# A change to a kernel

A Trainium2 kernel in raw Bass. Each change is traced through the code before it is run; then its result is given, and at the end why.

## The inputs

From the reference program:

~~~python
kernel_name = 'mk_macaron_d2_jaxref_r4_fb6e44'
~~~

The reference program's inputs, by name, type and shape:

~~~text
L0_attn_x: float32 [4, 1024, 256]
L0_attn_W_attn: float32 [768, 256]
L0_attn_W_proj: float32 [256, 256]
L0_ffn_kernel: float32 [256, 256]
L0_ffn_bias: float32 [256]
L0_ffn_a: float32 [256, 16]
L0_ffn_b: float32 [16, 256]
L1_attn_W_qkv: float32 [768, 256]
L1_attn_W_out: float32 [256, 256]
L1_attn_b_out: float32 [256]
L1_ffn_r1_w: float32 [128, 262]
L1_ffn_r1_b: float32 [128]
L1_ffn_r2_w: float32 [32, 128]
L1_ffn_w_up: float32 [32, 1024, 256]
L1_ffn_w_down: float32 [32, 256, 512]
L1_ffn_a_up: float32 [16, 256, 256]
L1_ffn_a_down: float32 [16, 256, 128]
~~~

## The kernel

This version passes the check below. Parts that the changes do not touch are left out, as marked.

~~~python
import collections
import itertools
from contextlib import ExitStack
import concourse.bass as bass
from concourse import mybir
ALU = mybir.AluOpType
ACT = mybir.ActivationFunctionType
F32 = mybir.dt.float32
BF16 = mybir.dt.bfloat16
I32 = mybir.dt.int32
AX_X = mybir.AxisListType.X
RMAX = bass.bass_isa.ReduceOp.max
P = 128
BATCH, SEQ, C = 4, 1024, 256
TOKENS = BATCH * SEQ
TILES = TOKENS // P
# ... lines 17 to 23 left out
class Stage:
    def __init__(self, nc, name):
        self.nc, self.name, self.ctx, self.sems = nc, name, ExitStack(), []
    def sb(self, name, shape, dt=F32):
        return self.ctx.enter_context(self.nc.sbuf_tensor(f"{self.name}_{name}", shape, dt))
    def sem(self, name):
        self.sems.append(self.nc.alloc_semaphore(name=f"{self.name}_{name}"))
        return self.sems[-1]
# ... lines 32 to 35 left out
class Chain:
    def __init__(self, eng, sem):
        self.eng, self.sem, self.base, self.n = eng, sem, 0, 0
    def link(self, ins):
        ins.then_inc(self.sem, 1)
        self.n += 1
        self.eng.wait_ge(self.sem, self.base + self.n)
    def enter(self, turn, per):
        self.outer, self.per = self.base + self.n, per
        self.base, self.n = turn * per + self.outer, 0
    def leave(self, turns):
        assert self.n == self.per, (self.n, self.per)
        self.base, self.n = self.outer + turns * self.per, 0
# ... lines 49 to 59 left out
    chain.link(nc.vector.scalar_tensor_tensor(out=tmp, in0=tmp, scalar=0.25, in1=tmp, op0=ALU.mult, op1=ALU.mult))
# ... lines 61 to 76 left out
def first_ffn(nc, s, o, w_dram, b_dram, a_dram, lora_b_dram, x_dram):
    st = Stage(nc, "ffn1")
    sb, sem = st.sb, st.sem
# ... lines 80 to 97 left out
    full, taken = banks.full, banks.taken
# ... lines 99 to 108 left out
    with nc.Block(no_gpsimd_drain=True) as block:
        @block.sync
        def _(sp):
# ... lines 112 to 116 left out
            for g in range(1, GROUPS):
                sp.dma_start(s.x[:, GT * g:GT * g + GT, :], x_view[g]).then_inc(x_in[g], 16)
                if g == 1:
                    sp.dma_start(bias_raw[:], b_dram.rearrange("(o c) -> o c", o=1).broadcast_to([P, C])).then_inc(bias_in, 16)
        @block.gpsimd
        def _(pool):
# ... lines 123 to 126 left out
            nc.gpsimd.affine_select(out=s.ident[:], in_=s.ident[:], compare_op=ALU.not_equal, fill=1.0,
                                    base=0, pattern=[[-1, P]], channel_multiplier=1).then_inc(ident_made, 1)
            chain.link(nc.gpsimd.memset(mask_f[:], 0.0))
            for level in range(7):
                n, size, at = 64 >> level, 4 << level, P - (P >> level)
                for half in range(2):
                    v = mask_f[:, half * P + at:half * P + at + n]
                    chain.link(nc.gpsimd.affine_select(out=v, in_=v, compare_op=ALU.is_ge, fill=MASKED,
                                                       base=half * P - size + 1, pattern=[[-size, n]],
                                                       channel_multiplier=1))
            for half in range(2):
                v = mask_f[:, half * P + P - 1:half * P + P]
                nc.gpsimd.affine_select(out=v, in_=v, compare_op=ALU.is_ge, fill=MASKED, base=half * P - 2 * P + 1,
                                        pattern=[[0, 1]], channel_multiplier=1).then_inc(mask_made, 1)
# ... lines 141 to 146 left out
            chain.link(nc.gpsimd.affine_select(out=o.tail_count[:, BT - 1:BT], in_=o.tail_count[:, BT - 1:BT],
                                               compare_op=ALU.is_ge, fill=2.0, base=P - 2, pattern=[[0, 1]],
                                               channel_multiplier=-1))
            chain.link(nc.gpsimd.affine_select(out=o.head_sum[:], in_=o.head_sum[:], compare_op=ALU.is_ge, fill=0.0,
                                               base=0, pattern=[[-HD, HEADS // CC]], channel_multiplier=1))
            chain.link(nc.gpsimd.affine_select(out=o.head_sum[:], in_=o.head_sum[:], compare_op=ALU.is_ge, fill=0.0,
                                               base=HD - 1, pattern=[[HD, HEADS // CC]], channel_multiplier=-1))
# ... lines 154 to 166 left out
            def bias(g):
# ... lines 168 to 170 left out
                nc.gpsimd.tensor_tensor(xg, xg, s.ffn_bias[:].rearrange("p (o c) -> p o c", o=1)
                                        .broadcast_to([P, GT, C]), ALU.add).then_inc(biased, 1)
# ... lines 173 to 184 left out
        def _(v):
# ... lines 186 to 214 left out
            nc.vector.tensor_copy(top_row[:], top[:].broadcast_to([1, P])).then_inc(top_made, 1)
# ... lines 216 to 258 left out
        def _(pe):
# ... lines 260 to 297 left out
        def _(act):
# ... lines 299 to 333 left out
HEADS, HD = 16, 16
QUAD = 4
# ... lines 336 to 347 left out
        self.bank, self.n, self.per = bank, n, per
# ... lines 349 to 352 left out
class Banks:
    def __init__(self, st):
        self.full = [st.sem(f"bank{b}_full") for b in range(8)]
        self.taken = [st.sem(f"bank{b}_taken") for b in range(8)]
        self.per = [0] * 8
    def start(self, eng):
        for count in self.full + self.taken:
            eng.sem_inc(count, 1)
# ... lines 361 to 371 left out
    sb = o.st.sb
# ... lines 373 to 387 left out
    at = (b * SC + j) * n
    return o.v_aug[:, at:at + n].rearrange("p (h d) -> p h d", d=HD + 1)
def load_quad(sp, o, n, k_hat, q_hat, landed):
    b, q = n // QUADS, n % QUADS
    rows = slice(q * QUAD * HD, (q + 1) * QUAD * HD)
    for i, part in enumerate(K_PARTS):
        sp.dma_start(k_hat[i * HD:(i + 1) * HD], o.k_parts[b, part, rows].rearrange("(h d) t -> d h t", d=HD)).then_inc(landed, 16)
    for i, part in enumerate(Q_PARTS):
        sp.dma_start(q_hat[i * HD:(i + 1) * HD], o.q_parts[b, part, rows].rearrange("(h d) t -> d h t", d=HD)).then_inc(landed, 16)
def attention_front(nc, s, o, wqkv_dram):
    st = Stage(nc, "attnf")
    sb, sem = st.sb, st.sem
# ... lines 400 to 413 left out
    full, taken = banks.full, banks.taken
# ... lines 415 to 438 left out
        sem(n) for n in ("w_in", "dve", "pool_chain", "normed", "tails_made", "sets_made"))
# ... lines 440 to 443 left out
    with nc.Block(no_gpsimd_drain=True) as block:
        @block.sync
        def _(sp):
            banks.start(sp)
            sp.dma_start(w[:], wqkv_dram.rearrange("(k p) f -> p k f", p=P)).then_inc(w_in, 16)
            for b in range(BATCH):
# ... lines 450 to 457 left out
                last = u_vt[b, BT // 2 - 1]
# ... lines 459 to 470 left out
        def _(pool):
# ... lines 472 to 487 left out
        def _(v):
# ... lines 489 to 520 left out
            def split(b, x, uses, parts, out_sem, done):
# ... lines 522 to 526 left out
                nc.vector.tensor_copy(parts[:, 0], x).then_inc(done, 1)
                v.wait_ge(done, NPART * b + 1)
                chain.link(nc.vector.tensor_tensor(r, x, parts[:, 0], ALU.subtract))
                nc.vector.tensor_copy(parts[:, 1], r).then_inc(done, 1)
                v.wait_ge(done, NPART * b + 2)
                nc.vector.tensor_tensor(parts[:, 2], r, parts[:, 1], ALU.subtract).then_inc(done, 1)
                v.wait_ge(done, NPART * b + 3)
# ... lines 534 to 563 left out
        def _(pe):
# ... lines 565 to 620 left out
        def _(act):
# ... lines 622 to 659 left out
def attention_main(nc, s, o, wproj_dram, router_drams):
    st = Stage(nc, "attnm")
    sb, sem = st.sb, st.sem
# ... lines 663 to 675 left out
    on = tail_v
# ... lines 677 to 680 left out
    A_TILES = [(0, 1), (2, 3), (4,), (5,), (6,), (7,)]
# ... lines 682 to 684 left out
        at = {}
# ... lines 686 to 693 left out
        at = backs()
# ... lines 695 to 714 left out
    full, taken = banks.full, banks.taken
# ... lines 716 to 739 left out
        sem(n) for n in ("dve", "probs_used", "m_split", "tl_ready", "tail_exp", "weighted", "tailv_made", "on_made", "ones_made"))
# ... lines 741 to 744 left out
    with nc.Block(no_gpsimd_drain=True) as block:
        @block.sync
        def _(sp):
# ... lines 748 to 774 left out
        def _(pool):
# ... lines 776 to 793 left out
        def _(v):
            chain = Chain(v, dve)
            def highest(n, h, t):
                u, tiles = u_a[n, h, t], A_TILES[t]
# ... lines 798 to 823 left out
            def weigh(b):
                z = b % 2
                v.wait_ge(tail_exp, b + 1)
                nc.vector.tensor_tensor(tail_p[:, z], tail_p[:, z], o.tail_count[:].rearrange("p (t o) -> p t o", o=1)
                                        .broadcast_to([P, BT, HEADS]), ALU.mult).then_inc(weighted, 1)
# ... lines 829 to 870 left out
        def _(pe):
# ... lines 872 to 972 left out
        def _(act):
# ... lines 974 to 1024 left out
EXPERTS, INTER, GROUPS_A, A_INTER = 32, 512, 16, 128
CAP = int(1.25 * TOKENS / EXPERTS)
SLOTS = EXPERTS * CAP
SCALE_A = 0.05
HIDDEN = C // 2
STATS = 5
PAIRS = (INTER + A_INTER) // P
EQ = 4
# ... lines 1033 to 1039 stand in the diff
PARTS = P // HALF
PT = TILES // PARTS
COLS = PT * P
HIGH = [4 ** k for k in range(6, -1, -1)]
LOW = [4 ** k for k in range(7, -1, -1)]
ROUNDS = len(HIGH) + len(LOW)
FETCH = [(0, 4), (1, 2), (3,)]
TAIL = EQ
SIDE, HOTS = 4, 8
class RouterSetup:
    def __init__(self, st, s, drams):
        self.s, self.drams = s, drams
        self.loaded, self.pool_chain = st.sem("loaded"), st.sem("router_chain")
        self.mean_w = st.sb("mean_w", [P, HIDDEN])
        self.ints = st.sb("ints", [P, P], I32)
        self.mine = st.sb("mine", [P, P], F32)
    def load(self, sp):
        s, loaded, mean_w = self.s, self.loaded, self.mean_w
        r1_dram, r1s_dram, mean_dram, r1b_dram, r2_dram = self.drams
        sp.dma_start(s.r1[:], r1_dram.rearrange("(k p) h -> p k h", p=P)).then_inc(loaded, 16)
        sp.dma_start(s.r1s[:], r1s_dram).then_inc(loaded, 16)
        sp.dma_start(mean_w[:], mean_dram.rearrange("(o h) -> o h", o=1).broadcast_to([P, HIDDEN])).then_inc(loaded, 16)
        sp.dma_start(s.r1b[:], r1b_dram.rearrange("(h o) -> h o", o=1)).then_inc(loaded, 16)
        sp.dma_start(s.r2[:], r2_dram).then_inc(loaded, 16)
    def constants(self, nc, pool):
        s, ints, pool_chain = self.s, self.ints, self.pool_chain
        chain = Chain(pool, pool_chain)
        at = 0
        for out, pattern, base, step in ((s.e_down, [[-1, EXPERTS]], EXPERTS, 0),
                                         (s.tile_no, [[1, 2 * TILES]], 0, 0), (s.row_no, [[0, 1]], 1, 1)):
            n = pattern[0][1]
# ... lines 1071 to 1078 stand in the diff
        chain.link(nc.gpsimd.tensor_copy(s.same_e[:].rearrange("p (j e) -> p j e", e=HALF), self.mine[:, 0:HALF].rearrange(
            "p (o e) -> p o e", o=1).broadcast_to([P, PARTS, HALF])))
        chain.link(nc.gpsimd.tensor_copy(s.fold[:], s.ident[:, 0:VALUES * HALF]))
        for j in range(1, P // (VALUES * HALF)):
            chain.link(nc.gpsimd.tensor_tensor(s.fold[:], s.fold[:], s.ident[:, VALUES * HALF * j:VALUES * HALF * (j + 1)], ALU.add))
        chain.link(nc.gpsimd.iota(ints[:, 0:P], [[1, P]], base=1, channel_multiplier=0))
        chain.link(nc.gpsimd.tensor_copy(self.mine[:], ints[:, 0:P]))
# ... lines 1086 to 1091 left out
        chain.link(nc.gpsimd.iota(ints[:, at:at + 4], [[1, 4]], base=0, channel_multiplier=0))
        chain.link(nc.gpsimd.tensor_copy(s.tries_no[:], ints[:, at:at + 4]))
        chain.link(nc.gpsimd.memset(s.may_under[:, 0:1], float(CAP - TOKENS) / PARTS))
        chain.link(nc.gpsimd.memset(s.may_under[:, 1:2], float(2 * CAP - TOKENS - TOKENS // 2) / PARTS))
        chain.link(nc.gpsimd.memset(s.may_under[:, 2:3], float(2 * CAP - TOKENS) / PARTS))
        chain.link(nc.gpsimd.memset(s.limit[:, 0:1], float(TOKENS - CAP)))
        chain.link(nc.gpsimd.memset(s.limit[:, 1:3], float(TOKENS - 2 * CAP)))
    def fold_mean(self, nc, v):
        s, loaded, mean_w = self.s, self.loaded, self.mean_w
        v.wait_ge(loaded, 80)
# ... lines 1102 to 1104 left out
def alloc_moe(nc, s):
    sb = nc.alloc_sbuf_tensor
    s.r1 = sb("r1", [P, CC, HIDDEN], F32)
    s.r1s = sb("r1s", [STATS, HIDDEN], F32)
    s.r1b = sb("r1b", [HIDDEN, 1], F32)
    s.r2 = sb("r2", [HIDDEN, EXPERTS], F32)
# ... lines 1111 to 1117 stand in the diff
    s.twice_b = sb("twice_b", [P, P], BF16)
    s.half = sb("half", [P, TILES], F32)
    s.tiny = sb("tiny", [P, 1], F32)
    s.tries_no = sb("tries_no", [P, 4], F32)
    s.may_under = sb("may_under", [P, 3], F32)
    s.limit = sb("limit", [P, 3], F32)
    s.fold = sb("fold", [P, VALUES * HALF], F32)
    s.xn_rows = nc.dram_tensor("xn_rows", (TOKENS, ROW), F32, kind="Internal").ap()
    s.x_sum = nc.dram_tensor("x_sum", (TOKENS + SPARE, C), F32, kind="Internal").ap()
class Moe:
    def __init__(self, nc, s, name, up_dram, down_dram, aup_dram, adown_dram, out=None):
# ... lines 1129 to 1138 left out
        self.of_pick = st.sb("of_pick", [P, QUADS_E, ST_TILES, 2])
        self.gather_i = st.sb("gather_i", [P, SLOT_TILES], I32)
        self.scatter_i = st.sb("scatter_i", [P, QUADS_E * 2 * ST_TILES], I32)
        self.up_in, self.down_in = ([st.sem(f"{n}_in{k}") for k in range(EQ)] for n in ("up", "down"))
        self.a_up_in, self.a_down_in = ([st.sem(f"a_{n}_in{k}") for k in range(EQ // 2)] for n in ("up", "down"))
        self.x_kept = st.sem("x_kept")
        self.total = s.x_sum if out is None else out
    def make_choices(self, nc, s):
# ... lines 1147 to 1151 left out
        self.choices = [Choice(nc, s, self, 0)]
        self.choices.append(Choice(nc, s, self, 1, self.choices[0]))
        self.xg = st.sb("xg", [P, 2, ST_TILES, ROW])
        self.x_in = [[st.sem(f"x_in{q}_{i}") for i in range(len(FETCH))] for q in range(2)]
        self.rows = s.xn_rows
    def gather(self, pool, quad):
        q = quad % 2
        for i, tiles in enumerate(FETCH):
            for k in tiles:
                at = quad * ST_TILES + k
                pool.indirect_dma_start(self.xg[:, q, k, :], None, self.rows,
                                        bass.IndirectOffsetOnAxis(ap=self.gather_i[:, at:at + 1], axis=0),
                                        bounds_check=TOKENS - 1, oob_is_err=True).then_inc(self.x_in[q][i], 16)
    def load_up(self, sp, e, k):
        sp.dma_start(self.w_up[k][:], self.drams[0][bass.ds(e, 1)].rearrange("o p c j -> (o p) c j")).then_inc(self.up_in[k], 16)
    def load_down(self, sp, e, k):
        sp.dma_start(self.w_down[k][:], self.drams[1][bass.ds(e, 1)].rearrange("o p c j -> (o p) c j")).then_inc(self.down_in[k], 16)
    def load_a_up(self, sp, g, k):
        sp.dma_start(self.a_up[k][:], self.drams[2][bass.ds(g, 1)].rearrange("o p c j -> (o p) c j")).then_inc(self.a_up_in[k], 16)
    def load_a_down(self, sp, g, k):
        sp.dma_start(self.a_down[k][:], self.drams[3][bass.ds(g, 1)].rearrange("o p j -> (o p) j")).then_inc(self.a_down_in[k], 16)
class Choice:
    def __init__(self, nc, s, m, half, earlier=None):
        self.nc, self.s, self.m, self.half = nc, s, m, half
        st, name = m.st, f"c{half}_"
        def sb(n, shape, dt=F32):
            return st.sb(name + n, shape, dt)
        self.score, self.above = sb("score", [P, COLS]), sb("above", [P, COLS])
        if earlier is None:
# ... lines 1181 to 1187 left out
        self.steps, self.level, self.quota, self.one = (sb(n, [P, 1]) for n in ("steps", "level", "quota", "one"))
        self.count, self.base = sb("count", [P, 2]), sb("base", [P, 2])
        self.pos = sb("pos", [P, 2, TILES], BF16)
        self.by_place = sb("by_place", [P, CAP])
        self.quads = QUADS_E // 2
        self.tiles = SLOT_TILES // 2
# ... lines 1194 to 1200 stand in the diff
            st.sem(name + n) for n in (
                "scored", "score_turned", "score_copied", "halved", "high_made", "low_made", "tried", "parted", "counted", "signed",
                "totaled", "tied", "offset", "placed", "place_turned", "pos_made", "valued", "hot_made", "slotted", "copied", "listed",
                "rows_known", "slots_made", "dve"))
        self.bank, self.score_bank = 4, 6 + half
    def of_half(self, rows):
        return rows[:, :, HALF * self.half:HALF * (self.half + 1)]
    def bind(self, v):
        self.chain = Chain(v, self.dve)
    def scores(self, v, missed, prob, groups=range(PT)):
        for g in groups:
            tiles = slice(g, TILES, PT)
            self.nc.vector.scalar_tensor_tensor(
                out=self.above[:, g * P:(g + 1) * P].rearrange("p (j e) -> p j e", e=HALF), in0=self.of_half(missed)[:, tiles],
                scalar=4.0, in1=self.of_half(prob)[:, tiles], op0=ALU.mult, op1=ALU.add).then_inc(self.scored, 1)
    def halves(self, v):
        nc = self.nc
        v.wait_ge(self.score_copied, 1)
        bits = self.score[:].bitcast(I32)
        nc.vector.memset(self.one[:], 1.0)
        nc.vector.tensor_scalar(self.n_above[:].bitcast(I32), bits, 16, None, ALU.arith_shift_right).then_inc(self.halved, 1)
        nc.vector.tensor_scalar(self.n_equal[:].bitcast(I32), bits, 0xFFFF, None, ALU.bitwise_and).then_inc(self.halved, 1)
# ... lines 1223 to 1246 left out
    def decide(self, v, k, split):
# ... lines 1248 to 1254 left out
        nc.vector.scalar_tensor_tensor(out=self.tries[:], in0=self.steps[:].broadcast_to([P, 4]), scalar=float((HIGH + LOW)[k]),
                                       in1=self.ahead[:], op0=ALU.mult, op1=ALU.add).then_inc(self.tried, 1)
    def ties(self, v):
# ... lines 1258 to 1260 left out
        nc.vector.tensor_scalar(self.above[:], self.score[:], self.level[:], None, ALU.is_gt, ALU.add, accum_out=self.count[:, 0:1])
        nc.vector.tensor_scalar(self.equal[:], self.score[:], self.level[:], None, ALU.is_equal, ALU.add,
                                accum_out=self.count[:, 1:2]).then_inc(self.tied, 1)
    def scan(self, v, i):
        nc, s = self.nc, self.s
        if i == 0:
            v.wait_ge(self.offset, 1)
            nc.vector.tensor_scalar(self.quota[:], s.ps[:, self.bank, 4:5], -1.0, float(CAP), ALU.mult, ALU.add)
            self.chain.link(nc.vector.tensor_copy(self.base[:], s.ps[:, self.bank, 6:8]))
        ones = self.one[:].broadcast_to([P, COLS])
        out, of = ((self.n_above, self.above), (self.n_equal, self.equal))[i]
        self.chain.link(nc.vector.tensor_tensor_scan(out[:], ones, of[:], self.base[:, i:i + 1], ALU.mult, ALU.add))
# ... lines 1273 to 1292 left out
    def hots(self, v, n):
# ... lines 1294 to 1297 left out
        self.nc.vector.tensor_tensor(
            self.m.hot[:, i, t // SIDE:(t + HOTS) // SIDE], self.m.place_no[:].rearrange("p (o n) q -> p o n q", o=1).broadcast_to(shape),
            self.pos[:, i, t:t + HOTS].rearrange("p (b o q) -> p b o q", o=1, q=SIDE).broadcast_to(shape),
            ALU.is_equal).then_inc(self.hot_made, 1)
    def lists(self, v):
        nc, s, m, chain = self.nc, self.s, self.m, self.chain
        of_pick = m.of_pick[:, self.quads * self.half:self.quads * (self.half + 1)]
        gather_i = m.gather_i[:, self.tiles * self.half:self.tiles * (self.half + 1)]
        scatter_i = m.scatter_i[:, 2 * self.tiles * self.half:2 * self.tiles * (self.half + 1)]
        held, token, added, spare = self.held, self.token, self.added, self.spare
        v.wait_ge(self.listed, 1)
        by_quad = held[:].rearrange("p n (q k) -> p n q k", k=ST_TILES)
# ... lines 1310 to 1316 left out
        of_quad = token[:].rearrange("p (q k) -> p q k", k=ST_TILES)
        first, second = of_pick[:, :, :, 0], of_pick[:, :, :, 1]
        chain.link(nc.vector.scalar_tensor_tensor(out=token[:], in0=held[:, 0], scalar=float(P), in1=held[:, 1],
                                                  op0=ALU.mult, op1=ALU.add))
        chain.link(nc.vector.tensor_scalar(second, of_quad, float(TOKENS), None, ALU.is_gt))
        chain.link(nc.vector.scalar_tensor_tensor(out=of_quad, in0=second, scalar=-float(TOKENS), in1=of_quad,
                                                  op0=ALU.mult, op1=ALU.add))
        nc.vector.tensor_scalar(gather_i, token[:], -1.0, 0.0, ALU.add, ALU.max).then_inc(self.rows_known, 1)
# ... lines 1325 to 1339 stand in the diff
    def lows(self, pool):
        pool.wait_ge(self.halved, 2)
        self.nc.gpsimd.tensor_scalar(self.equal[:], self.n_equal[:].bitcast(I32), 0.5, None, ALU.add).then_inc(self.low_made, 1)
    def values(self, pool):
        nc, s, m = self.nc, self.s, self.m
        for i in range(2):
            mine, out = self.of_half(m.pick[i]), m.value[:, i, self.half]
            nc.gpsimd.tensor_tensor(out[:, :, 0:HALF], mine, s.tile_no[:, i * TILES:(i + 1) * TILES].rearrange(
                "p (t o) -> p t o", o=1).broadcast_to([P, TILES, HALF]), ALU.mult)
# ... lines 1349 to 1353 left out
    def highs(self, act):
        act.wait_ge(self.halved, 2)
        self.nc.scalar.activation(self.score[:], self.n_above[:].bitcast(I32), ACT.Copy, bias=0.5).then_inc(self.high_made, 1)
# ... lines 1357 to 1374 left out
    def total(self, pe, k, split):
# ... lines 1376 to 1394 left out
    def offsets(self, pe):
        nc, s = self.nc, self.s
        pe.wait_ge(self.tied, 1)
        nc.tensor.matmul(s.ps[:, self.bank, 4:5], s.same_e[:], self.count[:, 0:1], start=True, stop=True)
        nc.tensor.matmul(s.ps[:, self.bank, 6:8], s.before_e[:], self.count[:], start=True, stop=True).then_inc(self.offset, 1)
# ... lines 1400 to 1405 left out
    def table(self, pe, k):
        pe.wait_ge(self.pos_made, 2)
        pe.wait_ge(self.hot_made, k + 1)
        last = 2 * TILES - 1
        for n in range(k * HOTS, (k + 1) * HOTS):
            i, t = divmod(n, TILES)
            rows = slice(t % 4 * VALUES * HALF, (t % 4 + 1) * VALUES * HALF)
# ... lines 1413 to 1423 left out
class RouterFront:
    RING = 3
    def __init__(self, nc, st, s, m):
        self.nc, self.s, self.m = nc, s, m
        sb, sem = st.sb, st.sem
# ... lines 1429 to 1444 left out
        self.full, self.taken = banks.full, banks.taken
    def store(self, sp, g):
        sp.wait_ge(self.var_made, g + 1)
        sp.dma_start(self.total_view[g], self.s.x[:, GT * g:GT * g + GT, :]).then_inc(self.m.x_kept, 16)
        sp.wait_ge(self.normed, g + 1)
        sp.dma_start(self.rows_view[g], self.xn[:, g % self.RING]).then_inc(self.rows_out[g % self.RING], 16)
    def stored(self, sp):
# ... lines 1452 to 1485 left out
    def extremes(self, v, g):
# ... lines 1487 to 1489 left out
        rows = self.xn[:, g % self.RING]
# ... lines 1491 to 1507 left out
    def count(self, act, g, ks):
        act.wait_ge(self.near_made, g + 1)
        if g >= 3:
            act.wait_ge(self.full[self.u_s[g - 3].bank], self.u_s[g - 3].after(0))
        for k in ks:
            ins = self.nc.scalar.activation(self.size[:, g % 2, k, :], self.near[:, g % 2, k, :], ACT.Sign,
                                            accum_out=self.stat[:, g % 3, k, 4:5])
            if k == GT - 1:
                ins.then_inc(self.counted, 1)
# ... lines 1517 to 1559 left out
        for before in (self.u_x[g, 0], self.u_x[g, 1], self.u_s[g]):
# ... lines 1561 to 1577 left out
        elif what in ("turn_s", "hidden", "logits"):
            {"turn_s": self.u_s, "hidden": self.u_h, "logits": self.u_l}[what][g] = use()
class Picks:
    STEPS = 11
    def __init__(self, nc, s, m, chain, tiles):
        self.nc, self.s, self.m, self.chain, self.tiles = nc, s, m, chain, tiles
        self.key = m.key[:, tiles]
    def step(self, n, made=None):
        nc, m, tiles, key = self.nc, self.m, self.tiles, self.key
        prob, pick1, pick2 = (of[:, tiles] for of in (m.prob, *m.pick))
        many = tiles.stop - tiles.start
# ... lines 1589 to 1591 left out
        down = self.s.e_down[:].rearrange("p (o e) -> p o e", o=1).broadcast_to([P, many, EXPERTS])
# ... lines 1593 to 1618 left out
PICKED = slice(0, TILES - 2 * GT)
def ffn_router(nc, s, name, m):
# ... lines 1621 to 1625 left out
    sem = st.sem
# ... lines 1627 to 1629 left out
    full, taken = banks.full, banks.taken
# ... lines 1631 to 1644 left out
    with nc.Block(no_gpsimd_drain=True) as block:
        @block.sync
        def _(sp):
# ... lines 1648 to 1652 left out
        def _(pool):
            def bias(g):
                pool.wait_ge(normed, g + 1)
                xg = s.x[:, GT * g:GT * g + GT, :]
                nc.gpsimd.tensor_tensor(xg, xg, s.ffn_bias[:].rearrange("p (o c) -> p o c", o=1)
                                        .broadcast_to([P, GT, C]), ALU.add).then_inc(biased, 1)
# ... lines 1659 to 1671 left out
        def _(v):
# ... lines 1673 to 1700 left out
            for tiles, last in ((slice(0, 4 * GT), 3), (slice(4 * GT, PICKED.stop), GROUPS - 3)):
                picks = Picks(nc, s, m, chain, tiles)
                v.wait_ge(taken[r.u_l[last].bank], r.u_l[last].after(0))
# ... lines 1704 to 1706 left out
        def _(pe):
# ... lines 1708 to 1736 left out
        def _(act):
# ... lines 1738 to 1771 left out
def route(nc, s, st, m, room):
    sb, sem = st.sb, st.sem
    prob, (pick1, pick2) = m.prob, m.pick
    first, second = m.choices
    key, col, done, rest = m.key, m.col, PICKED, slice(PICKED.stop, TILES)
    share, ints = room[:, 0:TILES * (ROW - C)], room[:, TILES * (ROW - C):TILES * (ROW - C) + CAP].bitcast(I32)
# ... lines 1778 to 1780 left out
        sem(n) for n in ("dve", "exped", "zeroed", "shared", "shares_out", "cleared", "counted"))
    share_view = s.xn_rows[:, C:ROW].rearrange("(t p) i -> p t i", p=P)
    def sync(sp):
        for k in range(EQ):
            m.load_up(sp, k, k)
            if k == EQ - 1:
                sp.wait_ge(second.scored, PT)
# ... lines 1788 to 1796 left out
    def gpsimd(pool):
        nc.gpsimd.iota(ints[:], [[1, CAP]], base=1, channel_multiplier=0).then_inc(counted, 1)
# ... lines 1799 to 1809 left out
    def scalar(act):
        nc.scalar.activation(prob[:, done], key[:, done], ACT.Exp).then_inc(exped, 1)
# ... lines 1812 to 1833 left out
    def vector(v):
        chain = Chain(v, dve)
        first.bind(v)
        def per_expert(c):
            return c.rearrange("p (t o) -> p t o", o=1).broadcast_to([P, TILES, EXPERTS])
        total, exp2, m1, m2 = (col[:, i, :] for i in (1, 3, 5, 6))
        def missed(choice):
            nc.vector.scalar_tensor_tensor(out=choice.of_half(key), in0=choice.of_half(pick1), scalar=-1.0,
                                           in1=choice.of_half(pick2), op0=ALU.add, op1=ALU.add)
        def shares(choice):
            chain.link(nc.vector.tensor_tensor(choice.of_half(prob), choice.of_half(prob), total.rearrange(
                "p (t o) -> p t o", o=1).broadcast_to([P, TILES, HALF]), ALU.mult))
# ... lines 1846 to 1850 left out
        nc.vector.tensor_reduce(total[:, done], prob[:, done], AX_X, ALU.add)
        v.wait_ge(exped, 2)
        v.wait_ge(m.picked, 1)
        chain.link(nc.vector.tensor_reduce(total[:, rest], prob[:, rest], AX_X, ALU.add))
        chain.link(nc.vector.reciprocal(total, total))
# ... lines 1856 to 1858 left out
        def beside(k):
            if k == 3:
                missed(second)
            elif k == 4:
                shares(second)
            elif 5 <= k < 5 + PT:
                second.scores(v, key, prob, [k - 5])
            elif k == 9:
                v.wait_ge(exped, 3)
                nc.vector.tensor_scalar(m1, total, unit[:], None, ALU.mult)
                chain.link(nc.vector.tensor_tensor(m2, total, exp2, ALU.mult))
            elif k == 10:
                chain.link(nc.vector.tensor_tensor(total, m1, m2, ALU.add))
            elif k == 11:
                chain.link(nc.vector.reciprocal(total, total))
            elif k == 12:
                chain.link(nc.vector.tensor_scalar(total, total, 0.5, None, ALU.mult))
            elif k == 13:
                v.wait_ge(cleared, 1)
                nc.vector.tensor_tensor(share[:, :, 0], m1, total, ALU.mult)
                nc.vector.tensor_tensor(share[:, :, 1], m2, total, ALU.mult).then_inc(shared, 1)
# ... lines 1880 to 1897 left out
def experts(nc, s, st, m, y):
    sb, sem = st.sb, st.sem
    w_up, w_down, a_up, a_down = m.w_up, m.w_down, m.a_up, m.a_down
    up_in, down_in, a_up_in, a_down_in = m.up_in, m.down_in, m.a_up_in, m.a_down_in
    of_pick, scatter_i, total, x_kept, xg, x_in = m.of_pick, m.scatter_i, m.total, m.x_kept, m.xg, m.x_in
    QE = EQ * CAP
    TURNS = EXPERTS // (2 * EQ)
    picked = sb("picked", [P, 2, ST_TILES, 2])
    weight = sb("weight", [P, 2, ST_TILES])
    xgT = sb("xgT", [P, 2, CC, QE])
# ... lines 1908 to 1914 stand in the diff
    full, taken = banks.full, banks.taken
    ORDER = []
    for n in range(2 * EQ):
        if n == 0:
            ORDER += [("x", 0, 0)]
            for i in range(PAIRS):
# ... lines 1921 to 1927 stand in the diff
        if n % EQ == EQ - 1:
            ORDER += [("tails", n // EQ, None)]
        ORDER += [("down", n, None)]
    u_up, u_down, u_x, u_tails, ring, pairs = {}, {}, {}, {}, 0, 0
    for what, n, i in ORDER:
# ... lines 1933 to 1935 left out
        elif what == "down":
            u_down[n] = banks.use(5)
# ... lines 1938 to 1943 left out
    X_OF = [next(i for i, tiles in enumerate(FETCH) if k in tiles) for k in range(EQ)]
    late = m.choices[1]
# ... lines 1946 to 1950 left out
    def with_steps():
        orders, at = [], 0
        for t in range(TURNS // 2):
            order = []
            for what, n, i in ORDER:
                order.append((what, n, i))
                searching = at < len(STEPS) and STEPS[at][0] in ("halves", "decide")
                if what == "up" and i in (0, 3) or what == "down" and not searching:
# ... lines 1959 to 1965 left out
    def sync(sp):
        banks.start(sp)
        for q in range(2):
            sp.sem_inc(y_free[q], 1)
        def turn(t, last):
            def reached(u):
                value = u.after(t)
                return value if isinstance(t, int) else sp.to_reg(value)
            up = [reached(u_up[n, INTER // P - 1]) for n in range(2 * EQ)]
            a_up = [reached(u_up[n, PAIRS - 1]) for n in range(1, 2 * EQ, 2)]
            down = [reached(u_down[n]) for n in range(EQ - 1, 2 * EQ, EQ)]
            def next_up(n):
                if n < 2 * EQ and not (last and n >= EQ):
                    sp.wait_ge(full[u_up[n, INTER // P - 1].bank], up[n])
                    m.load_up(sp, t * 2 * EQ + n + EQ, n % EQ)
# ... lines 1981 to 1999 stand in the diff
            turn(t, False)
        turn(TURNS - 1, True)
    def gpsimd(pool):
        def gather(quad):
            q = quad % 2
            if quad >= 2:
                for i in range(len(FETCH)):
# ... lines 2007 to 2060 stand in the diff
            pe.wait_ge(x_in[q][i], 16 * len(tiles) * t + 16 * len(tiles))
            pe.wait_ge(taken[u.bank], u.before(t))
            for k, tile in enumerate(tiles):
                for c in range(CC):
                    at = (k * CC + c) * P
                    ins = nc.tensor.transpose(s.ps[:, u.bank, at:at + P], xg[:, q, tile, c * P:(c + 1) * P], s.ident[:])
# ... lines 2067 to 2088 left out
        def down(t, n):
            q, k, u = n // EQ, n % EQ, u_down[n]
# ... lines 2091 to 2098 left out
        def tails(t, q):
# ... lines 2100 to 2103 left out
            for i in range(PAIRS):
                last = u_up[EQ * q + EQ - 1, i]
                pe.wait_ge(taken[last.bank], last.after(t))
                for k in range(EQ):
                    rows = slice((CAP - P) * k, (CAP - P) * (k + 1))
                    ins = nc.tensor.matmul(s.ps[rows, u.bank, 0:C], h[:, HELD[EQ * q + k], i, P:CAP], down_weight(k, i),
                                           start=(i == 0), stop=(i == PAIRS - 1), skip_group_check=True)
            ins.then_inc(full[u.bank], 1)
        def choose(step, k):
            if step == "decide":
                late.total(pe, k, False)
            elif step == "scan" and k == 0:
                late.offsets(pe)
            elif step == "position" and k == 0:
                late.turn_places(pe)
            elif step == "hots" and k > 0:
                late.table(pe, k - 1)
            elif step == "table":
                late.table(pe, 2 * TILES // HOTS - 1)
            elif step == "lists":
                late.turn_table(pe)
# ... lines 2125 to 2140 left out
    def scalar(act):
# ... lines 2142 to 2145 left out
        def copy_x(t, q, i):
            u, tiles = u_x[q, i], FETCH[i]
# ... lines 2148 to 2156 left out
        def weigh(t, q, tile):
            u = u_tails[q] if tile == TAIL else u_down[EQ * q + tile]
            act.wait_ge(full[u.bank], u.after(t))
            if tile == 0:
                act.wait_ge(y_free[q], t + 1)
# ... lines 2162 to 2187 left out
    def vector(v):
        late.bind(v)
        def weights(t, q):
            for i, tiles in enumerate(FETCH):
                v.wait_ge(x_in[q][i], 16 * len(tiles) * t + 16 * len(tiles))
# ... lines 2193 to 2238 left out
def dispatch(nc, s, name, m):
# ... lines 2240 to 2242 left out
    with nc.Block(no_gpsimd_drain=True) as block:
        @block.sync
        def _(sp):
# ... lines 2246 to 2248 left out
        def _(pool):
# ... lines 2250 to 2252 left out
        def _(pe):
# ... lines 2254 to 2256 left out
        def _(act):
# ... lines 2258 to 2260 left out
        def _(v):
# ... lines 2262 to 2265 left out
def linear_router(nc, s, name, m, wqk_dram, wv_dram, wout_dram, bout_dram):
    st = Stage(nc, name)
    sb, sem = st.sb, st.sem
    RING = 4
# ... lines 2270 to 2284 left out
    full, taken = banks.full, banks.taken
    w_in, vo_in, var_made, rstd_made, dve, ones_made = (
        sem(n) for n in ("w_in", "vo_in", "var_made", "rstd_made", "dve", "ones_made"))
# ... lines 2288 to 2341 left out
    with nc.Block(no_gpsimd_drain=True) as block:
        @block.sync
        def _(sp):
            banks.start(sp)
            for g in range(GROUPS):
                sp.dma_start(s.x[:, GT * g:GT * g + GT, :], x_view[g]).then_inc(x_in[g], 16)
                if g == 1:
# ... lines 2349 to 2351 left out
                    sp.dma_start(bias[:], bout_dram.rearrange("(o c) -> o c", o=1).broadcast_to([P, C])).then_inc(w_in, 16)
# ... lines 2353 to 2356 left out
        def _(pool):
# ... lines 2358 to 2361 left out
            def add_bias(b):
                pool.wait_ge(normed, BG * b + BG)
                xb = s.x[:, b * BT:(b + 1) * BT, :]
                nc.gpsimd.tensor_tensor(xb, xb, bias[:].rearrange("p (o c) -> p o c", o=1)
                                        .broadcast_to([P, BT, C]), ALU.add).then_inc(biased, 1)
# ... lines 2367 to 2382 left out
        def _(v):
# ... lines 2384 to 2422 left out
            late = Picks(nc, s, m, chain, slice(4 * GT, PICKED.stop))
# ... lines 2424 to 2478 left out
        def _(pe):
# ... lines 2480 to 2507 left out
            def accumulate(b, k):
# ... lines 2509 to 2519 left out
                else:
                    pe.sem_inc(used, 1)
# ... lines 2522 to 2581 left out
        def _(act):
# ... lines 2583 to 2690 left out
~~~

## The check

Each version is built for the chip and then run in the instruction-level simulator with its race detector on. The run must end, and the outputs must be finite and agree with the reference within bounds. A version can fail by a data race, a semaphore race, a deadlock, NaN or inf, wrong values, a read of memory that it has not written, or a refusal by the build. The simulator fills memory that was never written with NaN and refuses most reads of bytes that still belong to an earlier tile.

## Change 1, to the kernel above

~~~diff
--- before.py
+++ after.py
@@ -1033,7 +1033,7 @@
 ST_TILES = EQ * CAP // P
 SLOT_TILES = SLOTS // P
 ROW = C + 16
-SPARE = ST_TILES * P
+SPARE = 2 * ST_TILES * P
 QUADS_E = EXPERTS // EQ
 VALUES = 2
 HALF = EXPERTS // 2
@@ -1071,8 +1071,12 @@
             chain.link(nc.gpsimd.iota(ints[:, at:at + n], pattern, base=base, channel_multiplier=step))
             chain.link(nc.gpsimd.tensor_copy(out[:], ints[:, at:at + n]))
             at += n
-        chain.link(nc.gpsimd.iota(ints[:, at:at + ST_TILES], [[P, ST_TILES]], base=TOKENS + 1, channel_multiplier=1))
-        chain.link(nc.gpsimd.tensor_copy(s.spare_no[:], ints[:, at:at + ST_TILES]))
+        many = QUADS_E // 2 * 2 * ST_TILES
+        for n in range(QUADS_E // 4):
+            first = n * many // (QUADS_E // 4)
+            chain.link(nc.gpsimd.iota(ints[:, first:first + 4 * ST_TILES], [[ST_TILES * P, 2], [0, 2], [P, ST_TILES]], base=TOKENS + 1,
+                                      channel_multiplier=1))
+        chain.link(nc.gpsimd.tensor_copy(s.spare_no[:], ints[:, 0:many]))
         chain.link(nc.gpsimd.tensor_copy(self.mine[:, 0:HALF], s.ident[:, 0:HALF]))
         for j in range(1, PARTS):
             chain.link(nc.gpsimd.tensor_tensor(self.mine[:, 0:HALF], self.mine[:, 0:HALF], s.ident[:, HALF * j:HALF * (j + 1)], ALU.add))
@@ -1111,7 +1115,7 @@
     s.e_down = sb("e_down", [P, EXPERTS], F32)
     s.tile_no = sb("tile_no", [P, 2 * TILES], F32)
     s.row_no = sb("row_no", [P, 1], F32)
-    s.spare_no = sb("spare_no", [P, ST_TILES], F32)
+    s.spare_no = sb("spare_no", [P, QUADS_E // 2 * 2 * ST_TILES], F32)
     s.same_e = sb("same_e", [P, P], F32)
     s.before_e = sb("before_e", [P, P], F32)
     s.same_b = sb("same_b", [P, P], BF16)
@@ -1194,7 +1198,6 @@
         self.held = sb("held", [P, VALUES, self.tiles])
         self.token = sb("token", [P, self.tiles])
         self.added, self.spare = (sb(n, [P, self.quads, 2, ST_TILES]) for n in ("added", "spare"))
-        self.of_any, self.whole = sb("of_any", [P, self.quads, ST_TILES]), sb("whole", [P, self.quads, ST_TILES], I32)
         (self.scored, self.score_turned, self.score_copied, self.halved, self.high_made, self.low_made, self.tried, self.parted,
          self.counted, self.signed, self.totaled, self.tied, self.offset, self.placed, self.place_turned, self.pos_made,
          self.valued, self.hot_made, self.slotted, self.copied, self.listed, self.rows_known, self.slots_made, self.dve) = (
@@ -1325,15 +1328,9 @@
         nc.vector.tensor_scalar(first, second, -1.0, 1.0, ALU.mult, ALU.add)
         chain.link(nc.vector.tensor_tensor(added[:, :, 1], of_quad, second, ALU.mult))
         chain.link(nc.vector.tensor_tensor(added[:, :, 0], of_quad, added[:, :, 1], ALU.subtract))
-        spare_no = s.spare_no[:].rearrange("p (o k) -> p o k", o=1).broadcast_to([P, self.quads, ST_TILES])
-        chain.link(nc.vector.scalar_tensor_tensor(out=self.of_any[:], in0=of_quad, scalar=0.0, in1=spare_no,
-                                                  op0=ALU.is_equal, op1=ALU.mult))
-        nc.vector.scalar_tensor_tensor(out=self.whole[:], in0=of_quad, scalar=-1.0, in1=self.of_any[:],
-                                       op0=ALU.add, op1=ALU.add)
-        spare_no = s.spare_no[:].rearrange("p (o k) -> p o k", o=1).broadcast_to([P, 2 * self.quads, ST_TILES])
         chain.link(nc.vector.scalar_tensor_tensor(
-            out=spare[:].rearrange("p q i k -> p (q i) k"), in0=added[:].rearrange("p q i k -> p (q i) k"), scalar=0.0,
-            in1=spare_no, op0=ALU.is_equal, op1=ALU.mult))
+            out=spare[:].rearrange("p q i k -> p (q i k)"), in0=added[:].rearrange("p q i k -> p (q i k)"), scalar=0.0,
+            in1=s.spare_no[:], op0=ALU.is_equal, op1=ALU.mult))
         nc.vector.scalar_tensor_tensor(
             out=scatter_i, in0=added[:].rearrange("p q i k -> p (q i k)"), scalar=-1.0,
             in1=spare[:].rearrange("p q i k -> p (q i k)"), op0=ALU.add, op1=ALU.add).then_inc(self.slots_made, 1)
@@ -1908,7 +1905,7 @@
     gate = sb("gate", [P, PAIRS, CAP])
     HELD = [0, 1, 2, 3, 4, 0, 1, 2]
     h = sb("h", [P, EQ + 1, PAIRS, CAP])
-    y_out = sem("y_out")
+    y_out = [[sem(f"y_out{q}_{i}") for i in range(2)] for q in range(2)]
     y_free = [sem(f"y_free{q}") for q in range(2)]
     silu, chosen, weighed = sem("silu"), sem("chosen"), sem("weighed")
     banks = Banks(st)
@@ -1921,7 +1918,7 @@
                 ORDER += [("up", 0, i)]
                 if i in (1, 3):
                     ORDER += [("x", 0, (i + 1) // 2)]
-        if n == 1:
+        if n == 2:
             ORDER += [("x", 1, i) for i in range(len(FETCH))]
         if n + 1 < 2 * EQ:
             ORDER += [("up", n + 1, i) for i in range(PAIRS)]
@@ -1981,19 +1978,19 @@
                     if n % 2:
                         sp.wait_ge(full[u_up[n, PAIRS - 1].bank], a_up[n // 2])
                         m.load_a_up(sp, t * EQ + n // 2 + EQ // 2, n % EQ // 2)
+            def next_down(q, k):
+                m.load_down(sp, t * 2 * EQ + EQ * q + k, k)
+                if k % 2 == 0:
+                    m.load_a_down(sp, t * EQ + q * EQ // 2 + k // 2, k // 2)
             for q in range(2):
-                if last and q == 1:
-                    break
-                first = 0 if q == 0 else EQ + 2
-                for n in range(first, EQ * q + EQ):
-                    next_up(n)
-                sp.wait_ge(full[u_down[EQ * q + EQ - 1].bank], down[q])
+                loaded = isinstance(t, int) and t == 0 and q == 0
                 for k in range(EQ):
-                    m.load_down(sp, t * 2 * EQ + EQ * q + EQ + k, k)
-                    if k % 2 == 0:
-                        m.load_a_down(sp, t * EQ + (q + 1) * EQ // 2 + k // 2, k // 2)
-                    if q == 0 and k % 2:
-                        next_up(EQ + k // 2)
+                    next_up(EQ * q + k)
+                    if k + 1 < EQ and not loaded:
+                        next_down(q, k + 1)
+                if not (last and q == 1):
+                    sp.wait_ge(full[u_down[EQ * q + EQ - 1].bank], down[q])
+                    next_down(q + 1, 0)
         for t in range(TURNS // 2):
             turn(t, False)
         with sp.Fori(TURNS // 2, TURNS - 1) as t:
@@ -2007,54 +2004,59 @@
                     pool.wait_ge(taken[u_x[q, i].bank], u_x[q, i].after(quad // 2 - 1))
                 pool.wait_ge(chosen, quad - 1)
             m.gather(pool, quad)
-        stored = itertools.count(1)
-        def add(quad):
+        stored = collections.Counter()
+        def store(quad, i, tiles):
             q, t = quad % 2, quad // 2
-            choice, at = m.choices[quad // late.quads], quad % late.quads
-            whole = [choice.whole[:, at, k:k + 1] for k in range(EQ)]
-            first, second = ([scatter_i[:, (quad * 2 + i) * ST_TILES + k:(quad * 2 + i) * ST_TILES + k + 1]
-                              for k in range(ST_TILES)] for i in range(2))
-            def store(k, rows):
+            for k in tiles:
                 u = u_tails[q] if k == TAIL else u_down[EQ * q + k]
+                at = (quad * 2 + i) * ST_TILES + k
                 pool.wait_ge(taken[u.bank], u.after(t))
-                nc.gpsimd.indirect_dma_start(total, bass.IndirectOffsetOnAxis(ap=rows, axis=0),
+                nc.gpsimd.indirect_dma_start(total, bass.IndirectOffsetOnAxis(ap=scatter_i[:, at:at + 1], axis=0),
                                              y[:, q, k, :], None, bounds_check=TOKENS + SPARE - 1, oob_is_err=True,
-                                             compute_op=ALU.add).then_inc(y_out, 16)
-                return next(stored)
-            def landed(n):
-                if n > 0:
-                    pool.wait_ge(y_out, 16 * n)
-            done = add.done
-            landed(done)
-            if quad > 0:
-                pool.sem_inc(y_free[1 - q], 1)
-            if quad < QUADS_E - 1:
-                for rows in (first, second):
-                    for k in range(ST_TILES):
-                        done = store(k, rows[k])
-                    if rows is first:
-                        landed(done)
-            else:
-                for k in range(EQ - 1):
-                    done = store(k, whole[k])
-                    landed(done)
-                for rows in (first, second):
-                    for k in (TAIL, EQ - 1):
-                        done = store(k, rows[k])
-                    if rows is first:
-                        landed(done)
-            add.done = done
-        add.done = 0
+                                             compute_op=ALU.add).then_inc(y_out[q][i], 16)
+                stored[q, i] += 1
+        def landed(quad, i):
+            pool.wait_ge(y_out[quad % 2][i], 16 * stored[quad % 2, i])
         gather(1)
         late.lows(pool)
         pool.wait_ge(x_kept, 16 * GROUPS)
-        for quad in range(QUADS_E):
+        gather(2)
+        for quad in range(QUADS_E - 2):
+            one, other = (0, 1) if quad % 2 == 0 else (1, 0)
+            store(quad, one, range(EQ - 1))
+            if quad > 0:
+                landed(quad - 1, one)
+                pool.sem_inc(y_free[1 - quad % 2], 1)
+            store(quad, one, (TAIL, EQ - 1))
+            if quad == 0:
+                gather(3)
+            elif quad == QUADS_E // 2:
+                gather(quad + 2)
+            landed(quad, one)
+            store(quad, other, range(ST_TILES))
             if quad + 2 == QUADS_E // 2:
                 pool.wait_ge(late.slots_made, 1)
-            if quad + 2 < QUADS_E:
                 gather(quad + 2)
-            add(quad)
-        pool.wait_ge(y_out, 16 * add.done)
+                gather(quad + 3)
+            elif quad == QUADS_E // 2:
+                gather(quad + 3)
+        a, b = QUADS_E - 2, QUADS_E - 1
+        store(a, 0, (0, 1))
+        landed(a - 1, 0)
+        pool.sem_inc(y_free[1], 1)
+        landed(a, 0)
+        store(a, 1, (0, 1))
+        landed(a, 1)
+        store(a, 0, (2, TAIL, 3))
+        landed(a, 0)
+        store(a, 1, (2, TAIL, 3))
+        store(b, 1, (0, 1))
+        landed(a, 1)
+        landed(b, 1)
+        store(b, 0, (0, 1, 2, TAIL, 3))
+        landed(b, 0)
+        store(b, 1, (2, TAIL, 3))
+        landed(b, 1)
     def tensor(pe):
         def turn_x(t, q, i):
             u, tiles = u_x[q, i], FETCH[i]
~~~

### Trace

1. Hunks in order.
 - `SPARE` 640 → 1280.
 - `spare_no` is filled by two iotas into `ints[:, 0:40]`, and its shape goes from 5 to 40 columns.
 - `of_any` and `whole` are dropped; `lists` loses two vector instructions, and `spare` now reads a flat `spare_no`.
 - `y_out` becomes four semaphores `[q][i]`.
 - The `x` items of quad parity 1 move from n == 1 to n == 2 in `ORDER`.
 - The sync engine interleaves `next_up` and `next_down`, touching `w_up`, `w_down`, `a_up`, `a_down`.
 - The Pool stream gets a new gather, scatter and wait order on `xg`, `y`, `total`, `y_free`, `slots_made`.

2. Constants. CAP = 160, ST_TILES = 5, SLOT_TILES = 40, QUADS_E = 8, TURNS = 4, and `many` = 8 // 2 * 2 * 5 = 40. The loop runs n = 0, 1 with `first` = 0, 20 and width 20. The pattern `[[640, 2], [0, 2], [128, 5]]` names 2·2·5 = 20 elements, in order (quad parity, i, k). `spare` has layout (q 4, i, k), so columns 0–19 cover quads 0, 1 and columns 20–39 cover quads 2, 3. The match is exact. The largest value is 4097 + 640 + 512 + 127 = 5376, which less 1 is 5375 = TOKENS + SPARE − 1, inside `bounds_check`.

3. Does the iota overwrite live `ints`? Before it, the loop used columns 0–96 (32 + 64 + 1), and each `tensor_copy(out[:], ints[...])` went through `chain.link`, which waits. `at` stays 97, so the later `ints[:, at:at + 4]` is in range. The rebinding of `n` and `first` touches no printed later line. Both iotas and the copy are linked, so Pool core skew does not matter. Int values below 2^24 convert exactly.

4. `lists`. `added[:, :, 1]` and `added[:, :, 0]` are both linked before `spare` reads them, and `spare` is linked before `scatter_i`. All operands are [P, 40] fp32 in SBUF. The removed link was on the choice's own chain, where each wait uses the running `self.n`. Printed readers of `whole` are only the removed `add`. The 140 added bytes of `spare_no` are offset by 160 removed per choice only while the choices are allocated.

5. Which scatters may overlap? The list i = 0 holds first picks and i = 1 holds second picks. A token has one first pick, so lists of equal i never share a token row, in any quads. Unequal i may share one. Every other slot goes to a spare row keyed by (parity, k, p), shared by both i and by quads of equal parity. The Trainium skill's DMA page says that an accumulate beside another access of the same bytes loses additions until the earlier semaphore is awaited.

6. Pool by hand.
 - Quad 0: five i = 0 stores, `landed(0, 0)` at 80, five i = 1 stores.
 - Quad 1 (`one` = 1): `store(1, 1, 0..2)` overlaps only (0, 1), with equal i and other parity. Then `landed(0, 1)` at 80, y_free[0], two more stores, `landed(1, 1)` at 80, then five i = 0 stores with no i = 1 outstanding.
 - Quad 2: i = 0 stores beside (1, 0); quad 0's same-parity spares have landed. `landed(1, 0)`, y_free[1], the remaining i = 0 stores, `landed(2, 0)`, i = 1.
 - Quads 3–5 repeat this; quad 5 leaves (5, 0) in flight.

7. Tail, a = 6, b = 7. `store(6, 0, (0, 1))` runs beside (5, 0): equal i, other parity. Both land. (6, 1) tiles 0, 1 run and land; (6, 0) with 2, TAIL, 3 runs and lands; (6, 1) with 2, TAIL, 3 runs beside (7, 1) with 0, 1: equal i, other parity. Both land, then (7, 0) lands, then (7, 1) finishes and lands. Each of the four semaphores gets 20 · 16 = 320 and all last batches are awaited.

8. Could one DMA's partial increments satisfy another's wait? Each `landed` asks for 16 times everything issued so far on that semaphore, so only full completion meets it. Splitting by q and i keeps quad 1's new stores off the semaphore awaited for quad 0.

9. Is `y[:, q]` released too early? At quad 1 both (0, 0) and (0, 1) have landed; at quad 2 both (1, 1) and (1, 0); at the tail (5, 1) landed in its own trip and (5, 0) just before the inc. Act waits `y_free[q], t + 1`. The values are 1 initially, then 2, 3, 4 from quads 1, 3, 5 for q = 0 and from quads 2, 4 and the tail for q = 1. The maximum needed is 4, so the lost eighth-quad increment is not missed.

10. Can Pool and the others block each other? gather(3) follows the stores of quad 0 down 3 and needs quad 1's transposes. Those are at n = 2, before down 2, hence already issued. gather(4) and gather(5) follow quad 2's stores and need `slots_made`, chosen ≥ 3 and ≥ 4, and quad 3's transposes at n = 2 of turn 1, which use data from gather(3). y_free[1] for quad 3 was given before. gather(6) and gather(7) in quad 4 have the same shape. The tail's y_free[1] needs only quad 6 down 0, 1 and (5, 0). No cycle shows. `slots_made` is now awaited later than before, so it holds back fewer stores.

11. Are gathers complete and safe? Quads 1, 2, 3, 4, 5, 6, 7 each appear once; quad 0 is not in printed lines of either version. `taken` plus `chosen` guard every overwrite of `xg`. Quads 4–7 read `gather_i` and `scatter_i` after `slots_made`.

12. `ORDER`. The `x` items of quad 1 precede `up` 4, which is emitted at n = 3. Bank use numbers derive from `ORDER`, so the shift is counted. The bank choice lines are left out.

13. Sync, turn 0, q = 0: `loaded` is true, so only `next_up(0..3)` load experts 4–7; the downs of quad 0 had to be preloaded for the earlier loop too, since its first down load was expert 4. Then the wait on down 3 and `next_down(1, 0)`: expert 4, group 2. With q = 1: after `next_up(4)` down 5 goes into slot 1, then 6 with group 3, then 7; wait down 7, `next_down(2, 0)` gives expert 8, group 4. In turn 2 `loaded` is False, and the same sums hold. Last turn: q = 1 still loads 29, 30, 31, `next_up` is a no-op, and no load passes 31.

14. Are down slots free? Every load of a quad follows the wait on the previous quad's down 3, and PE issues `tails` before that down; the skill's tensor page gives matmul completion in program order. Is a weight late for ever? down 1 loads after up 0, down 2 after up 1, down 3 after up 2, all ahead of their uses; up 7 loads after up 3 and before the down 3 wait, and up 4–6 earlier. Each slot gets one load per quad, as before.

15. Three more semaphores fit no printed limit. Does anything else depend on the old spare size? `x_sum` uses `SPARE` in its shape. The `out` tensor and any initialising of spare rows are in lines left out; the printed lines show no token output reading them.

16. Nothing found fails. The riskiest access is an accumulate of one quad beside the next quad's. It is closed by equal i, the parity term `[ST_TILES * P, 2]`, and `landed(quad, one)` before switching i. The forecast is a pass, with residual risk in unseen spare-row handling and the iota's three-dimensional pattern on a flat output.

Verdict before the run: it passes the check (chance of passing: 83 in 100).

### Result

The version passed the check. It also gave the right result on a Trainium2 chip.

## Why change 1 passed

A near version failed with a semaphore race:

~~~text
SemaphoreRace: Pool (I-10337) waits for semaphore $176 moe1e_y_out >= 160, which can be met by Pool (I-10307) (incremented it to 96), Pool (I-10311) (incremented it to 112), Pool (I-10315) (incremented it to 128), Pool (I-10319) (incremented it to 144), Pool (I-10323) (incremented it to 160) and also by Pool (I-10319) (incremented it to 144), Pool (I-10323) (incremented it to 160), Pool (I-10327) (incremented it to 176), Pool (I-10331) (incremented it to 192), Pool (I-10335) (incremented it to 208): on hardware the wait may pass after either.
~~~

From that version to this one (the hunks that bear on the fault; one other is left out):

~~~diff
--- before.py
+++ after.py
@@ -1906,5 +1906,5 @@
     HELD = [0, 1, 2, 3, 4, 0, 1, 2]
     h = sb("h", [P, EQ + 1, PAIRS, CAP])
-    y_out = sem("y_out")
+    y_out = [[sem(f"y_out{q}_{i}") for i in range(2)] for q in range(2)]
     y_free = [sem(f"y_free{q}") for q in range(2)]
     silu, chosen, weighed = sem("silu"), sem("chosen"), sem("weighed")
@@ -2005,5 +2005,5 @@
                 pool.wait_ge(chosen, quad - 1)
             m.gather(pool, quad)
-        stored = itertools.count(1)
+        stored = collections.Counter()
         def store(quad, i, tiles):
             q, t = quad % 2, quad // 2
@@ -2014,25 +2014,25 @@
                 nc.gpsimd.indirect_dma_start(total, bass.IndirectOffsetOnAxis(ap=scatter_i[:, at:at + 1], axis=0),
                                              y[:, q, k, :], None, bounds_check=TOKENS + SPARE - 1, oob_is_err=True,
-                                             compute_op=ALU.add).then_inc(y_out, 16)
-                done = next(stored)
-            return done
+                                             compute_op=ALU.add).then_inc(y_out[q][i], 16)
+                stored[q, i] += 1
+        def landed(quad, i):
+            pool.wait_ge(y_out[quad % 2][i], 16 * stored[quad % 2, i])
         gather(1)
         late.lows(pool)
         pool.wait_ge(x_kept, 16 * GROUPS)
         gather(2)
-        done = 0
         for quad in range(QUADS_E - 2):
             one, other = (0, 1) if quad % 2 == 0 else (1, 0)
             store(quad, one, range(EQ - 1))
             if quad > 0:
-                pool.wait_ge(y_out, 16 * done)
+                landed(quad - 1, one)
                 pool.sem_inc(y_free[1 - quad % 2], 1)
-            done = store(quad, one, (TAIL, EQ - 1))
+            store(quad, one, (TAIL, EQ - 1))
             if quad == 0:
                 gather(3)
             elif quad == QUADS_E // 2:
                 gather(quad + 2)
-            pool.wait_ge(y_out, 16 * done)
-            done = store(quad, other, range(ST_TILES))
+            landed(quad, one)
+            store(quad, other, range(ST_TILES))
             if quad + 2 == QUADS_E // 2:
                 pool.wait_ge(late.slots_made, 1)
~~~

The riskiest place is quad 1. `store(quad, one, range(EQ - 1))` issues three accumulating scatters before Pool waits for quad 0's last five.

In the near version all scatters raised one `y_out`. Ten stores of quad 0 made `done` = 10. Three stores of quad 1 followed, and then came `pool.wait_ge(y_out, 16 * done)`, that is 160. The message names exactly this: the increments to 96 through 160 (stores 6 to 10), or those to 144 through 208 (stores 9 to 13), can meet the wait. Stores 6 to 8 could then be unlanded when `y_free[0]` is raised.

Here `y_out[q][i]` sends quad 1's stores to `y_out[1][1]`, while `landed(0, 1)` waits for 80 on `y_out[0][1]`, where five stores have been issued and no more. `stored[q, i]` makes every `landed` ask for all that was issued on its semaphore.

The rule comes from the message, and the Trainium skill's DMA page agrees: when DMAs in flight share a semaphore, a later one's early completions can fill an earlier one's count.

The old kernel also had one `y_out`, but each `landed(done)` came before the next store was issued.

The trace in hindsight. The forecast was right. Step 8 decided it: each wait equals 16 times everything issued on its semaphore. Recounted, the four semaphores end at 320 each, and `y_free` reaches 4 on both sides.

Step 15 is false where it says "fit no printed limit": the Trainium skill gives 256 hardware semaphores per NeuronCore. The build accepted the three added. Step 4 is false where it says that all operands are fp32: the output `scatter_i` is a slice of a tensor allocated as `I32`, as it was before the change.

Step 3's "`at` stays 97" and step 12's bank use rest partly on left-out lines, as does step 15 on initialising spare rows. The simulator pass settles that the build takes the iota pattern and that the reordered waits end. The chip run gave the right result, so the spare rows did no harm there.

To carry over. When a change issues new DMAs before waiting for older ones, check that the awaited semaphore receives nothing from the new ones, that the wait counts everything already issued on it, or that the increments it does not count are ordered after those it counts.
